# A change to a kernel

A Trainium2 kernel in Tile. Each change is traced through the code before it is run; then its result is given, and at the end why.

## The inputs

From the reference program:

~~~python
kernel_name = 'mk_macaron_d2_jaxref_r4_27bbb6'
~~~

The reference program's inputs, by name, type and shape:

~~~text
L0_attn_x: float32 [4, 1024, 256]
L0_attn_W: float32 [32, 256]
L0_attn_b: float32 [32]
L0_ffn_w_gate: float32 [704, 256]
L0_ffn_w_up: float32 [704, 256]
L0_ffn_w_down: float32 [256, 704]
L1_attn_w_attn: float32 [768, 256]
L1_attn_b_attn: float32 [768]
L1_attn_w_proj: float32 [256, 256]
L1_attn_b_proj: float32 [256]
L1_ffn_gate_w: float32 [256, 8]
L1_ffn_gate_b: float32 [8]
L1_ffn_sw1: float32 [1, 256, 512]
L1_ffn_sb1: float32 [1, 512]
L1_ffn_sw2: float32 [1, 256, 256]
L1_ffn_sb2: float32 [1, 256]
L1_ffn_rw1: float32 [8, 256, 512]
L1_ffn_rb1: float32 [8, 512]
L1_ffn_rw2: float32 [8, 256, 256]
L1_ffn_rb2: float32 [8, 256]
~~~

## The kernel

This version passes the check below. Parts that the changes do not touch are left out, as marked.

~~~python
import math
from contextlib import ExitStack, contextmanager
import concourse.bass as bass
import concourse.tile as tile
from concourse import mybir
from concourse._compat import with_exitstack
from concourse.masks import make_identity
F16 = mybir.dt.float16
BF16 = mybir.dt.bfloat16
F32 = mybir.dt.float32
I32 = mybir.dt.int32
U32 = mybir.dt.uint32
# ... lines 13 to 15 left out
PSUM = bass.MemoryType.PSUM
DRAM = bass.MemoryType.DRAM
P = 128
D = 256
B = 4
T = 1024
NT = T // P
I = 704
IH = I // 2
HD = 16
LK = 32
NF = 6
NE = 8
SL = 256
NJ = 2 * B * T // SL + NE - 1
RG = B * T
ROW = 2 * D + 16
WE = 4 * 2 * D + 4 * D
SX = 2.0 ** 11
SW = 2.0 ** 10
SB = 2.0 ** 12
# ... lines 37 to 42 stand in the diff
SY = 2.0 ** 8
NEG = -1e30
STEP_A = 5.5
LAST = 2
FRONT = 6
# ... lines 48 to 51 left out
class Lane:
# ... lines 53 to 58 left out
    def step(self, dt):
        self.credit = min(self.credit + dt, 2 * dt)
        while self.gens and self.credit > 0 and not self.held:
            r = next(self.gens[0], self)
            if r is self:
                self.gens.pop(0)
# ... lines 65 to 69 left out
    def finish(self, gen):
        while gen in self.gens:
            self.held = False
            for _ in self.gens.pop(0):
                pass
class LnSums:
    def __init__(self, kern, x, n, t0, tag):
        self.kern, self.nc, self.x, self.t0, self.tag = kern, kern.nc, x, t0, tag
        self.s, self.nm = kern.st([P, 2, n], tag + "lsum"), kern.st([P, n], tag + "nm")
    def dump(self):
        return self.kern.rows.tile([P, D], BF16, tag="rdump", name=self.kern.name("rdump"))
    def sums(self, tiles):
        for i in tiles:
            self.nc.scalar.activation(
                self.dump(), self.x[:, self.t0 + i], AF.Copy, accum_out=self.s[:, 0, i : i + 1]
# ... lines 85 to 93 left out
    def coef(self, scale):
# ... lines 95 to 98 left out
class Kern:
    def __init__(self, ctx, tc, ins, out):
        self.ctx, self.tc, self.nc, self.ins, self.out = ctx, tc, tc.nc, ins, out
# ... lines 102 to 104 left out
        self.dram = pool("dram", 1, space=DRAM)
        self.n = 0
    def name(self, s):
        self.n += 1
        return f"{s}_{self.n}"
# ... lines 110 to 113 left out
    def row_tiles(self, b):
        xs = self.rows.tile([P, NT, ROW], F16, tag="rxs", bufs=self.nrows, name=self.name("rxs"))
        xt = self.rows.tile([P, 4, T], F16, tag="rxt", bufs=2, name=self.name("rxt"))
        return xs, xt
    def st(self, shape, tag, dtype=F32, bufs=None):
        kw = {} if bufs is None else {"bufs": bufs}
        return self.small.tile(shape, dtype, tag=tag, name=self.name(tag), **kw)
# ... lines 121 to 124 left out
    def ln_coef(self, x, tiles, scale):
# ... lines 126 to 128 left out
        st = self.st([P, n, 6], "bst")
# ... lines 130 to 140 left out
    def ln_rstd(self, nm, var, scale, tag=""):
# ... lines 142 to 148 left out
        for _ in range(3):
# ... lines 150 to 157 left out
    def fp4_scale(self, src, pool, tag, scale, eng, v=None, bufs=1):
        nc = self.nc
        g, nb = src.shape[1], src.shape[3]
        st = lambda nm, dt=F32: pool.tile([P, g, nb], dt, tag=tag + nm, bufs=2, name=self.name(tag + nm))
        am, sc, iv, sh, sl = st("am"), st("sc"), st("iv"), st("sh", BF16), st("sl", F16)
# ... lines 163 to 168 left out
        nc.scalar.activation(m, v, AF.Abs, scale=QABS)
# ... lines 170 to 179 left out
        nc.vector.scalar_tensor_tensor(r, m, QONE, v, ALU.max, ALU.subtract, reverse1=True)
# ... lines 181 to 189 left out
    def ffn_weights(self, keep):
        nc, ins = self.nc, self.ins
        self.wgu = {}
        with self.tc.tile_pool(name="wprep", bufs=1) as wp:
            for nm in ("w_gate", "w_up"):
# ... lines 195 to 201 left out
                sc = self.fp4_scale(w.rearrange("p c (b j) -> p c j b", j=16), wp, "w4", SW, nc.vector, v, 2)
# ... lines 203 to 219 left out
            sc = self.fp4_scale(w.rearrange("p c (b j) -> p c j b", j=16), wp, "w4d", SW, nc.gpsimd, vv)
# ... lines 221 to 224 left out
    def ffn(self, pool, batches):
# ... lines 226 to 242 left out
        def p0(k):
# ... lines 244 to 246 left out
            for i in range(2):
                c = 2 * (q % 2) + i
                sc, bi = (a[:, c : c + 1] for a in stats[k // 2])
# ... lines 250 to 260 left out
        def p2(k):
            xt = xts.pop(k)
            h = hs[k] = pool.tile([P, 2, 16, I // 16], F32, tag="ah", bufs=3, name=self.name("ah"))
            for i in range(2):
                lhs = [(xt[:, 4 * i + c], xt[:, 4 * i + 2 + c]) for c in range(2)]
                ps = self.psum.tile([P, 3 * 512], F32, tag="gateup", bufs=2, name=self.name("gateup"))
# ... lines 267 to 282 left out
        def p4(k):
            ht = hts.pop(k)
            po = pos[k] = self.psum.tile([P, 2, D], F32, tag="down", bufs=1, name=self.name("down"))
# ... lines 286 to 291 left out
        def p5(k):
            x, q = self.x[batches[k // npair]], k % npair
            xt = x[:, 2 * q : 2 * q + 2]
# ... lines 295 to 351 left out
    def local_consts(self, bg):
        nc, ins = self.nc, self.ins
# ... lines 354 to 368 left out
    def local(self, b, pool):
        nc = self.nc
        x = self.x[b]
        xs, xt = self.row_tiles(b)
        yield from self.ln_split(xs, xt, x, True)
        ps = self.bank()[:, : NT * LK].rearrange("p (t k) -> p t k", k=LK)
# ... lines 375 to 411 left out
        for t in range(0, NT, 2):
            po = self.bank().rearrange("p (i d) -> p i d", i=2)
# ... lines 414 to 425 left out
    def moe_weights(self, bg):
        nc, ins, const = self.nc, self.ins, self.const
# ... lines 428 to 442 left out
        rows = b2d[:, :30].rearrange("i (r e) d -> i r e d", e=NE + 2)
# ... lines 444 to 455 left out
        nc.scalar.activation(h, t, AF.Copy, scale=SB2)
        nc.scalar.activation(t, t, AF.Copy, scale=SB2)
# ... lines 458 to 466 left out
    def splits(self, bg, jobs):
# ... lines 468 to 470 left out
        for i in range(n + 3):
# ... lines 472 to 481 left out
            if 1 <= i < n + 1:
                k = i - 1
                src, shape, scale, dst, store = jobs[k]
# ... lines 485 to 495 left out
    def moe_consts(self):
        nc, const = self.nc, self.const
        tile_ = lambda nm, shape, dt=F32: const.tile(shape, dt, name=nm)
        ints = lambda nm, shape: self.rows.tile(shape, I32, tag="int", bufs=1, name=nm)
        row = ints("rowi", [P, 1])
        nc.gpsimd.iota(row, pattern=[[0, 1]], base=0, channel_multiplier=1)
        self.rowf = tile_("rowf", [P, 1])
        nc.vector.tensor_copy(self.rowf, row)
        nc.vector.tensor_scalar(row, row, 31, None, ALU.bitwise_and)
        self.midrow = tile_("midrow", [P, 1])
        hi = tile_("midhi", [P, 1])
        nc.vector.tensor_scalar(self.midrow, row, 10.0, None, ALU.is_ge)
        nc.vector.tensor_scalar(hi, row, 20.0, None, ALU.is_lt)
# ... lines 509 to 515 left out
        self.pk = [tile_(f"pk{i}", [P, 2, B * NT]) for i in range(2)]
        self.cnt = [tile_(f"cnt{i}", [P, NE]) for i in range(2)]
        self.tei = tile_("tei", [P, NJ], I32)
        self.rowi = tile_("rowsi", [P, NJ], I32)
# ... lines 520 to 529 left out
        k = ints("tki", [P, B * NT])
        nc.gpsimd.iota(k, pattern=[[P, B * NT]], base=0, channel_multiplier=1)
        self.tokid = tile_("tokid", [P, B * NT])
# ... lines 533 to 538 left out
        nc.gpsimd.iota(k, pattern=[[SL, NJ], [P, 2]], base=2 * B * T, channel_multiplier=1)
# ... lines 540 to 542 left out
        nc.gpsimd.iota(k, pattern=[[RG, NE]], base=0, channel_multiplier=0)
        self.e0 = tile_("e0", [P, NE])
        nc.vector.tensor_copy(self.e0, k)
        self.ones = tile_("ones", [P, P], BF16)
        nc.gpsimd.memset(self.ones, 1.0)
        self.tri = tile_("tri", [P, P], BF16)
        nc.gpsimd.affine_select(
            self.tri, self.ones, pattern=[[1, P]], compare_op=ALU.is_gt, fill=0.0, base=0, channel_multiplier=-1
        )
        self.slots = [self.dram.tile([NE * RG, ROW], F16, name=f"slots{i}") for i in range(2)]
        for sl in self.slots:
            v = sl.rearrange("(e r) f -> r e f", e=NE)
            for h in range(SL // P):
                nc.scalar.dma_start(v[h * P : (h + 1) * P], self.zero)
        self.rout = self.dram.tile([2 * B * T + NJ * SL, D], F32, name="rout")
        self.rwd = self.dram.tile([P, NE, WE], F16, name="rwd")
        self.xtd = [self.dram.tile([P, 4, T], F16, name=f"xtd{b}") for b in range(B)]
        self.cwt = [tile_(f"cwt{b}", [P, 2, P], F16) for b in range(B)]
        self.sw = tile_("sw", [P, 1, WE], F16)
        self.gw = tile_("gw", [P, 2, 2, NE], F16)
        self.rb1 = tile_("rb1", [NE, 2 * D])
        self.sb1 = tile_("sb1", [P, 4])
        self.gb = tile_("gb", [P, NE])
        self.b2 = tile_("b2", [P, D], F16)
    def gate(self, m, b):
        nc, tc = self.nc, self.tc
        pool, slots, cnt = self.rows, self.slots[m], self.cnt[m]
# ... lines 570 to 577 stand in the diff
            nc.sync.dma_start(self.xtd[b], xt)
        ps = self.bank()[:, : NT * NE].rearrange("p (t e) -> p t e", e=NE)
        for t in range(NT):
            tk = slice(t * P, (t + 1) * P)
            self.mm3(
                ps[:, t],
                [(xt[:, k, tk], xt[:, 2 + k, tk]) for k in range(2)],
# ... lines 585 to 587 left out
        p1, p2 = self.pk[m][:, 0, s], self.pk[m][:, 1, s]
        o1, o2 = oh[:, 0], oh[:, 1]
        bc = lambda a: a.unsqueeze(2).to_broadcast((P, NT, NE))
        row = lambda a: a.unsqueeze(1).to_broadcast((P, NT, NE))
        r = self.st([P, NT], "crr")
        tmp = self.st([P, NT, NE], "ctmp")
        nc.vector.scalar_tensor_tensor(prob, ps, 1.0 / (SX * SW), row(self.gb), ALU.mult, ALU.add)
        nc.vector.tensor_reduce(r, prob, AX.X, ALU.max)
        nc.vector.tensor_tensor(prob, prob, bc(r), ALU.subtract)
# ... lines 597 to 601 left out
        for p_, o_ in ((p1, o1), (p2, o2)):
            nc.vector.tensor_reduce(p_, prob, AX.X, ALU.max)
            nc.vector.tensor_tensor(tmp, prob, bc(p_), ALU.is_equal)
            nc.vector.tensor_tensor(tmp, tmp, row(self.desc), ALU.mult)
            nc.vector.tensor_reduce(r, tmp, AX.X, ALU.max)
            nc.vector.tensor_tensor(o_, tmp, bc(r), ALU.is_equal)
            if o_ is o1:
# ... lines 609 to 614 stand in the diff
        tot = pf[:, 256 : 256 + NE]
        nc.tensor.matmul(pf[:, : NT * NE], self.tri, mask.rearrange("p t e -> p (t e)"), start=True, stop=False)
        for k in range(1, NT):
            nc.tensor.matmul(ps[:, k:], self.ones, mask[:, : NT - k], start=False, stop=k == NT - 1)
        for t in range(NT):
            nc.tensor.matmul(tot, self.ones, mask[:, t], start=t == 0, stop=t == NT - 1)
        base = self.st([P, NE], "cbase")
        pos = self.st([P, NT, NE], "cpos")
        slot = self.st([P, 2, NT], "cslot")
        sloti = self.st([P, 2, NT], "csloti", I32)
        nc.vector.tensor_tensor(base, cnt, self.e0, ALU.add)
        nc.vector.tensor_tensor(cnt, cnt, tot, ALU.add)
        nc.vector.tensor_tensor(pos, ps, row(base), ALU.add)
        sel = one([P, 2, NT, NE], "sel")
        nc.vector.tensor_tensor(sel, oh, pos.unsqueeze(1).to_broadcast((P, 2, NT, NE)), ALU.mult)
        nc.vector.tensor_reduce(slot, sel, AX.X, ALU.add)
        nc.vector.tensor_copy(sloti, slot)
        for k in range(2):
            for t in range(NT):
                ins = nc.gpsimd.indirect_dma_start(
                    slots, bass.IndirectOffsetOnAxis(ap=sloti[:, k, t : t + 1].bitcast(U32), axis=0), xs[:, t], None
                ).ins
                if b or k or t:
                    tc.declare_no_dep(ins, group=f"scatter{m}", reason="different rows")
                tc.add_to_no_dep_group(f"scatter{m}", ins)
        yield 2.0
        cw = self.st([P, NT, NE + 2], "ccw")
        nc.vector.memset(cw[:, :, NE:], 1.0)
        nc.vector.tensor_tensor(cw[:, :, :NE], o1, bc(p1), ALU.mult)
        nc.vector.tensor_tensor(tmp, o2, bc(p2), ALU.mult)
# ... lines 645 to 649 left out
        nc.vector.scalar_tensor_tensor(
            cq[:, :, 20 : 21 + NE], cw[:, :, : NE + 1], SCW, cq[:, :, : NE + 1], ALU.mult, ALU.subtract
# ... lines 652 to 654 left out
        self.gated[b] = xt[:, :2], xt[:, 2:]
        yield 1.0
    def shared(self, m, b, pool, xt=None):
        nc = self.nc
        cwt = self.cwt[b]
        if xt is None:
            xt = pool.tile([P, 4, T], F16, tag="cxt", bufs=1, name=self.name("cxt"))
            nc.sync.dma_start(xt, self.xtd[b])
            xt = xt[:, :2], xt[:, 2:]
# ... lines 664 to 666 left out
        for c in range(2):
            cs = slice(c * 4 * P, (c + 1) * 4 * P)
            ht = pool.tile([P, 2, 2, 4 * P], F16, tag="cht", bufs=1, name=self.name("cht"))
            for fc in range(2):
                ps = self.big()
                for ab in range(2):
                    fs = slice(ab * D + fc * P, ab * D + (fc + 1) * P)
                    self.mm3(
                        ps[:, ab],
                        [(wv[:, 0, k, fs], wv[:, 1, k, fs]) for k in range(2)],
                        [(xt[0][:, k, cs], xt[1][:, k, cs]) for k in range(2)],
                    )
                h = pool.tile([P, 4 * P], F32, tag="csh", bufs=1, name=self.name("csh"))
                nc.scalar.activation(h, ps[:, 0], AF.Silu, scale=1.0 / (SX * SW), bias=self.sb1[:, fc : fc + 1])
                yield 1.0
                nc.vector.scalar_tensor_tensor(h, ps[:, 1], self.sb1[:, 2 + fc : 3 + fc], h, ALU.add, ALU.mult)
                nc.scalar.activation(ht[:, 0, fc], h, AF.Copy, scale=SM / (SX * SW))
                yield 1.0
                nc.vector.scalar_tensor_tensor(ht[:, 1, fc], h, SM / (SX * SW), ht[:, 0, fc], ALU.mult, ALU.subtract)
                yield 2.0
            for i in range(0, 4, 2):
                t = 4 * c + i
                po = self.big()[:, :, :D]
                for r in range(2):
                    tk = slice((i + r) * P, (i + r + 1) * P)
                    self.mm3(
# ... lines 693 to 695 left out
                        last=False,
# ... lines 697 to 700 left out
                xt_ = self.x[b][:, t : t + 2]
                nc.vector.scalar_tensor_tensor(xt_, po, 0.5 / (SM * SW), xt_, ALU.mult, ALU.add)
                yield 1.0
    def slot_tiles(self, m, pool):
# ... lines 705 to 720 left out
        nc.vector.tensor_tensor(start, end, nt, ALU.subtract)
# ... lines 722 to 724 left out
        col = lambda a: a.unsqueeze(1).to_broadcast((P, NJ, NE))
        nc.vector.memset(past[:, :, :1], 1.0)
        nc.vector.tensor_tensor(
            past[:, :, 1:], col(end), self.jt.unsqueeze(2).to_broadcast((P, NJ, NE)), ALU.is_le
        )
        nc.vector.tensor_tensor(pick, past[:, :, :NE], past[:, :, 1:], ALU.subtract)
# ... lines 731 to 736 left out
        lo, r0, hi = one([P, NJ], "lo"), one([P, NJ], "r0"), picked["cnt"]
        nc.vector.tensor_tensor(lo, self.jt, picked["start"], ALU.subtract)
        nc.vector.tensor_scalar(lo, lo, float(SL), None, ALU.mult)
        nc.vector.tensor_scalar(r0, hi, -float(SL), 0.0, ALU.add, ALU.max)
        nc.vector.tensor_tensor(r0, r0, lo, ALU.min)
        row = one([P, NJ], "row")
        nc.vector.scalar_tensor_tensor(row, self.te, float(RG), r0, ALU.mult, ALU.add)
        nc.vector.tensor_copy(self.rowi, row)
# ... lines 745 to 750 left out
        nc.vector.tensor_scalar(self.bt[:, 2:], pb[:, 2:], SX * SW, None, ALU.mult)
        two = lambda a: a.unsqueeze(2).to_broadcast((P, NJ, 2))
        rk, v, w = one([P, NJ, 2], "rk"), self.valid, one([P, NJ, 2], "w")
        nc.vector.tensor_tensor(rk, two(r0), self.rank.unsqueeze(1).to_broadcast((P, NJ, 2)), ALU.add)
        nc.vector.tensor_tensor(v, rk, two(lo), ALU.is_ge)
        nc.vector.tensor_tensor(w, rk, two(hi), ALU.is_lt)
        nc.vector.tensor_tensor(v, v, w, ALU.mult)
        nc.vector.tensor_tensor(w, v, self.junk, ALU.mult)
        nc.vector.tensor_tensor(self.jv, self.junk, w, ALU.subtract)
    def routed(self, m, pool):
        nc, tc = self.nc, self.tc
        slots = self.slots[m]
        rw = self.rw
        DVE, SP = mybir.EngineType.DVE, mybir.EngineType.SP
        st = {}
        def load(j):
            r0 = nc.values_load(
                self.rowi[0:1, j : j + 1], engines=[SP], min_val=0, max_val=NE * RG - SL,
                skip_runtime_bounds_check_because="it starts SL rows before the end of a region at most",
            )
# ... lines 771 to 779 stand in the diff
            )
            w = pool.tile([P, WE], F16, tag="cwe", bufs=3, name=self.name("cwe"))
# ... lines 782 to 794 stand in the diff
                for ab in range(2):
                    fs = slice(ab * D + fc * P, ab * D + (fc + 1) * P)
                    self.mm3(
                        ps[:, fc, ab * SL : (ab + 1) * SL],
                        [(wv[:, 0, k, fs], wv[:, 1, k, fs]) for k in range(2)],
                        [(xt[:, k], xt[:, 2 + k]) for k in range(2)],
                    )
            h = pool.tile([P, 2, SL], F32, tag="crh", name=self.name("crh"))
            ht = pool.tile([P, 2, 2, SL], F16, tag="crt", name=self.name("crt"))
            for fc in range(2):
                nc.scalar.activation(
                    h[:, fc], ps[:, fc, :SL], AF.Silu, scale=1.0 / (SX * SW), bias=self.bt[:, fc, j : j + 1]
                )
                nc.vector.scalar_tensor_tensor(
                    h[:, fc], ps[:, fc, SL : 2 * SL], self.bt[:, 2 + fc, j : j + 1], h[:, fc], ALU.add, ALU.mult
# ... lines 810 to 818 stand in the diff
                tk = slice(i * P, (i + 1) * P)
                self.mm3(
                    po[:, i],
                    [(ht[:, 0, k, tk], ht[:, 1, k, tk]) for k in range(2)],
# ... lines 823 to 829 stand in the diff
                ).ins
# ... lines 831 to 836 stand in the diff
                load(j + 1)
            if j < NJ:
                first(j)
            if j:
                second(j - 1)
            yield
    def load_experts(self, es):
        for e in es:
# ... lines 845 to 871 stand in the diff
        jobs = []
        for nm, dst, n in (("w_attn", self.wa, 6), ("w_proj", self.wp, 2)):
            for c in range(n):
                def turn(q, dst=dst[:, :, c * P : (c + 1) * P]):
                    nc.sync.dma_start_transpose(dst, q.rearrange("p a d -> p (a d)"))
                jobs.append((ins["L1_attn_" + nm][c * P : (c + 1) * P], (P, D), SW, turn, None))
        yield from self.splits(bg, jobs)
    def attn_consts(self, bg):
        nc, ins, const = self.nc, self.ins, self.const
        self.wa = const.tile([P, 4, 3 * D], F16, name="wa")
        self.wp = const.tile([P, 4, D], F16, name="wp")
        ba = ins["L1_attn_b_attn"]
        self.bqk = const.tile([P, 4], F32, name="bqk")
        with nc.allow_non_contiguous_dma("a bias by the partition"):
            nc.scalar.dma_start(self.bqk, ba[: 2 * D].rearrange("(c p) -> p c", p=P))
        nc.vector.tensor_scalar(self.bqk[:, :2], self.bqk[:, :2], SQ, None, ALU.mult)
        nc.vector.tensor_scalar(self.bqk[:, 2:], self.bqk[:, 2:], SK, None, ALU.mult)
        self.bv = const.tile([P, D], F32, name="bv")
        nc.scalar.dma_start(self.bv, ba[2 * D :].unsqueeze(0).to_broadcast((P, D)))
        self.bp = const.tile([P, D], F32, name="bp")
        nc.scalar.dma_start(self.bp, ins["L1_attn_b_proj"].unsqueeze(0).to_broadcast((P, D)))
        self.identb = const.tile([P, P], BF16, name="identb")
        nc.vector.tensor_copy(self.identb, self.ident)
        odd = const.tile([P, 2], I32, name="oddi")
# ... lines 896 to 900 left out
        kp = self.rows.tile([P, 6, P], F32, tag="rxt", bufs=2, name="kprep")
        low, zero = kp[:, 0], kp[:, 1]
        nc.gpsimd.memset(low, NEG)
        nc.gpsimd.memset(zero, 0.0)
        for i, sg in enumerate((1, -1)):
            m, e = kp[:, 2 + i], kp[:, 4 + i]
            nc.gpsimd.affine_select(m, zero, pattern=[[-sg, P]], compare_op=ALU.is_ge, fill=NEG, base=0, channel_multiplier=sg)
# ... lines 908 to 911 left out
        self.qkd = [self.dram.tile([2, 2, D, T], F16, name=f"qkd{b}") for b in range(B)]
    def attention(self, pool, before):
        nc = self.nc
        NH = D // HD
        NS = 4
        rw = self.rw.rearrange("p e f -> p (e f)")
        arena = lambda i: rw[:, i * 2 * T : (i + 1) * 2 * T]
        qs = [arena(2 * i).rearrange("p (a t) -> p a t", a=2) for i in range(NS)]
        ks = [arena(2 * i + 1).rearrange("p (a t) -> p a t", a=2) for i in range(NS)]
        heads = lambda a: a.rearrange("p (t h d) -> p t h d", t=NT, d=32)
# ... lines 922 to 934 stand in the diff
                x = self.x[b]
                xs, xts[b] = self.row_tiles(b)
                for _ in range(4):
                    next(before, None)
                    yield
                yield from self.ln_split(xs, xts[b], x, False)
                nc.gpsimd.tensor_tensor(x, x, self.bp.unsqueeze(1).to_broadcast((P, NT, D)), ALU.add)
            xt = xts[b]
            for i in range(2):
                fc = 2 * i + e
                ps = self.big()
                for h in range(2):
                    hs = slice(h * 512, (h + 1) * 512)
                    fs = slice(fc * P, (fc + 1) * P)
                    self.mm3(
                        ps[:, h],
                        [(self.wa[:, c, fs], self.wa[:, 2 + c, fs]) for c in range(2)],
                        [(xt[:, c, hs], xt[:, 2 + c, hs]) for c in range(2)],
# ... lines 953 to 956 left out
                for o in (f, v(0)):
                    nc.scalar.activation(
                        o, ps, AF.Identity, scale=(SK if i else SQ) / (SX * SW), bias=self.bqk[:, fc : fc + 1]
                    )
                nc.vector.tensor_tensor(v(1), f, v(0), ALU.subtract)
                nc.sync.dma_start(self.qkd[b][i, :, e * P : (e + 1) * P].rearrange("a p t -> p a t"), q)
                yield
            ps = self.big()
            vs = slice(2 * D + e * P, 2 * D + (e + 1) * P)
            for t in range(NT):
                tk = slice(t * P, (t + 1) * P)
                self.mm3(
                    ps[:, t // 4, (t % 4) * P : (t % 4 + 1) * P],
                    [(xt[:, k, tk], xt[:, 2 + k, tk]) for k in range(2)],
                    [(self.wa[:, k, vs], self.wa[:, 2 + k, vs]) for k in range(2)],
                )
            for i in range(2):
                nc.vector.scalar_tensor_tensor(
                    va[(2 * b + e) % 3][:, 4 * i : 4 * i + 4, :, :HD],
                    ps[:, i].rearrange("p (t h d) -> p t h d", t=4, d=HD), 1.0 / (SX * SW),
                    self.bv[:, e * P : (e + 1) * P].rearrange("p (h d) -> p h d", d=HD).unsqueeze(1)
                    .to_broadcast((P, 4, NH // 2, HD)),
                    ALU.mult, ALU.add,
                )
            yield
        def stack(u):
            b, g = divmod(u, 4)
            for i, st in ((0, qs[u % NS]), (1, ks[u % NS])):
                src = self.qkd[b][i, :, g * 64 : (g + 1) * 64].rearrange("a (p s r) t -> a s r p t", s=2, r=HD)
                for s in range(2):
                    for j, a in enumerate(((0, 0, 1), (0, 1, 0))[i]):
                        o = 64 * s + HD * j
                        (nc.sync, nc.scalar)[i].dma_start(st[o : o + HD], src[a, s])
            yield
        def maxima(u):
            q, k = qs[u % NS], ks[u % NS]
            mx = pool.tile([P, 2, 2, 2, NT], F32, tag="dmx", name=self.name("dmx"))
            for t in range(NT):
                for p in range(2):
                    for c in range(1 + t // 4):
                        k0, k1 = 512 * c, min(512 * (c + 1), (t + 1) * P)
                        n = k1 - k0
                        ps = self.big()
                        for s in range(2):
                            o = 64 * s
                            last = k1 == (t + 1) * P
                            nc.tensor.matmul(
                                ps[:, s, :n], q[o : o + 3 * HD, p, t * P : (t + 1) * P],
                                k[o : o + 3 * HD, p, k0:k1], start=True, stop=not last,
                            )
                            if last:
                                nc.tensor.matmul(ps[:, s, n - P : n], self.identb, self.dmask[0], start=False, stop=True)
                        nc.vector.tensor_reduce(mx[:, c, :, p, t], ps[:, :, :n], AX.X, ALU.max)
                        yield n
            nc.vector.tensor_tensor(mx[:, 0, :, :, 4:], mx[:, 0, :, :, 4:], mx[:, 1, :, :, 4:], ALU.max)
            nc.vector.tensor_scalar(
# ... lines 1013 to 1019 stand in the diff
                    mt[16 * s : 16 * s + 16],
                )
        pend, late = [], []
        def products():
            po, kt, c0, pr, u, hf, last = pend.pop(0)
            b, g = divmod(u, 4)
            for i in range(4):
                v = va[(2 * b + g // 2) % 3][:, kt, 4 * (g % 2) + i]
                nc.tensor.matmul(
                    po[32 * i : 32 * i + 32, c0:], v, pr[i // 2][:, i % 2, : 512 - c0],
                    start=kt == 0, stop=last, tile_position=(0, 32 * i),
                )
            if last:
                o = pool.tile([P, 512], F32, tag="dpo", bufs=1, name=self.name("dpo"))
                nc.vector.tensor_copy(o, po)
                late.append([2, o, b, g, hf])
        def finish():
# ... lines 1037 to 1040 left out
            _, o, b, g, hf = late.pop(0)
# ... lines 1042 to 1047 left out
            iv = self.st([P, 4, 4], "div")
            nc.vector.reciprocal(iv, trh[:, :, :, HD])
            yf = pool.tile([P, 4, 4, HD], F32, tag="dyf", name=self.name("dyf"))
            nc.vector.tensor_tensor(yf, trh[:, :, :, :HD], iv.unsqueeze(3).to_broadcast((P, 4, 4, HD)), ALU.mult)
            yv = lambda a: ys[b][:, 4 * hf : 4 * hf + 4, a, 64 * g : 64 * g + 64]
            yff = yf.rearrange("p t h d -> p t (h d)")
            nc.vector.tensor_scalar(yv(0), yff, SY, None, ALU.mult)
            nc.vector.scalar_tensor_tensor(yv(1), yff, SY, yv(0), ALU.mult, ALU.subtract)
        def back(u):
            q, k = qs[u % NS], ks[u % NS]
            for hf in range(2):
                po = self.bank()
                nk = 4 * hf + 4
                for kt in range(nk):
                    q0 = max(512 * hf, kt * P)
                    c0 = q0 - 512 * hf
                    n = 512 - c0
                    pr = []
                    for p in range(2):
                        ps = self.big()
                        for s in range(2):
                            o = 64 * s
                            diag = kt >= 4 * hf
                            nc.tensor.matmul(
                                ps[:, s, :n], k[o : o + 3 * HD + 1, p, kt * P : (kt + 1) * P],
                                q[o : o + 3 * HD + 1, p, q0 : 512 * (hf + 1)], start=True, stop=not diag,
                            )
                            if diag:
                                nc.tensor.matmul(ps[:, s, :P], self.identb, self.dmask[1], start=False, stop=True)
                        pt = pool.tile([P, 2, 512], F32, tag="dpt", bufs=3, name=self.name("dpt"))
                        nc.scalar.activation(pt[:, :, :n], ps[:, :, :n], AF.Exp, scale=1.0 / (4 * SQ * SK))
                        pr.append(pt)
                        if p == 0:
# ... lines 1081 to 1084 left out
                    pend.append((po, kt, c0, pr, u, hf, kt == nk - 1))
                    yield n
        def project(b):
            x, y = self.x[b], ys[b]
            for t in range(NT):
                yt = pool.tile([P, 4, P], F16, tag="dyt", name=self.name("dyt"))
                nc.sync.dma_start_transpose(yt, y[:, t].rearrange("p a d -> p (a d)"))
                po = self.bank()[:, :D]
                self.mm3(
                    po,
# ... lines 1095 to 1097 left out
                nc.vector.scalar_tensor_tensor(x[:, t], po, 1.0 / (SY * SW), x[:, t], ALU.mult, ALU.add)
                yield
        nu = 4 * B
        cols = 2 * P * NT * (NT + 1) // 2
        jobs = []
        for u in range(nu):
            b, g = divmod(u, 4)
# ... lines 1105 to 1114 left out
        def advance(pos):
            for j in list(jobs):
                gen, a, z, n, _, b = j
# ... lines 1118 to 1123 left out
                if pos >= z:
                    for _ in gen:
# ... lines 1126 to 1134 left out
        for u in range(nu):
            at = 0
            for n in back(u):
                at += n
                advance(u + at / cols)
                yield done.pop() if done else None
# ... lines 1141 to 1144 left out
        while jobs:
            pos += 0.05
            advance(pos)
            yield done.pop() if done else None
    def mixture(self, m, lane, rest):
        with self.tc.tile_pool(name=self.name("c"), bufs=2, reuse_waits="tile") as wk:
            def fill(bs):
                for b in bs:
                    yield from self.shared(m, b, wk, None if b in self.kept[m] else self.gated[b])
            first = fill(((2, 0), (0, 1))[m])
            while lane.gens:
                lane.release()
                lane.step(4.0)
                for _ in range(2):
                    next(first, None)
                next(rest, None)
            self.slot_tiles(m, wk)
            for g in (first, self.routed(m, wk)):
                for _ in g:
                    next(rest, None)
            for _ in rest:
# ... lines 1166 to 1173 stand in the diff
        pool = lambda name, bufs=1: tc.tile_pool(name=self.name(name), bufs=bufs, reuse_waits="tile")
        @contextmanager
        def psum(banks):
            with tc.tile_pool(name=self.name("psum"), bufs=1, space=PSUM, reuse_waits="tile") as self.psum:
# ... lines 1178 to 1180 left out
        def rows(n):
            with pool("rows") as self.rows:
                self.nrows = n
                yield
        xin = self.ins["L0_attn_x"]
        self.x = [self.const.tile([P, NT, D], F32, name=f"x{b}") for b in range(B)]
# ... lines 1187 to 1192 left out
        def prepare(bg):
            self.zero = self.rows.tile([P, NT, ROW], F16, tag="rxs", bufs=2, name="zero")
            nc.gpsimd.memset(self.zero, 0.0)
# ... lines 1196 to 1202 left out
        with rows(2):
            with pool("fw") as fw:
                self.ffn_weights(fw)
                for b in range(1, B):
                    load(b)
                with pool("bg") as bg, pool("ab", 2) as wk, psum(1):
                    back = prepare(bg)
                    lane = Lane()
                    last = {}
                    for k in self.ffn(wk, list(range(B)) * 2):
                        if k is not None:
                            b, q = divmod(k + FRONT, npair)
                            if q == 0 and B <= b < 2 * B:
                                lane.finish(last[b - B])
                            b, q = divmod(k - 4, npair)
                            if b >= 0 and q == 1:
                                if b < B:
                                    last[b] = self.local(b, wk)
                                    lane.add(last[b])
                                else:
                                    lane.add(self.gate(0, b - B))
                            if q == 3:
                                lane.release()
                            for _ in range(2 if k >= 0 else 0):
                                next(back, None)
                        lane.step(STEP_A)
                    for _ in back:
                        pass
            with pool("rw") as rwp, psum(2):
                self.rw = rwp.tile([P, NE, WE], F16, name="rw")
# ... lines 1233 to 1237 left out
        with rows(1), pool("rw") as rwp, psum(2):
            self.rw = rwp.tile([P, NE, WE], F16, name="rw2")
            if len(stages) > 4:
                with pool("d", 2) as wk:
                    lane = Lane()
                    arena = lambda i: self.rw.rearrange("p e f -> p (e f)")[:, i * 2 * T : (i + 1) * 2 * T]
                    for b in (1, 3):
                        if b == 3:
                            xt = [arena(i).rearrange("p (a t) -> p a t", a=2) for i in (4, 6)]
                        else:
                            xt = self.rows.tile([P, 4, T], F16, tag="rxt", bufs=2, name=self.name("cxt"))
                            xt = xt[:, :2], xt[:, 2:]
# ... lines 1250 to 1256 stand in the diff
                                break
                        lane.release()
                        lane.step(STEP_D)
            elif len(stages) > 3:
                with pool("y") as wk:
# ... lines 1262 to 1268 stand in the diff
        if len(stages) in (3, 5):
            for b in range(B):
                nc.sync.dma_start(self.out[b].rearrange("(n p) d -> p n d", p=P), self.x[b])
_INS = [
# ... lines 1273 to 1278 left out
def kernel_body(ctx: ExitStack, tc: tile.TileContext, ins, out, stages="ABACDC"):
    Kern(ctx, tc, ins, out).run(stages)
_OUTS = [((B, T, D), "float32")]
# ... lines 1282 to 1299 left out
~~~

## The check

Each version is built for the chip and then run in the instruction-level simulator with its race detector on. The run must end, and the outputs must be finite and agree with the reference within bounds. A version can fail by a data race, a semaphore race, a deadlock, NaN or inf, wrong values, a read of memory that it has not written, or a refusal by the build. The simulator fills memory that was never written with NaN and refuses most reads of bytes that still belong to an earlier tile. Tile gives a tile its slot at its first write; tiles of one tag take their slots in the order in which the code first writes them, while other ready work may be reordered; a deadlock over slots is found when the kernel is built. The race detector takes semaphore waits and drains, with what follows from them, as order. Queue order serves between TensorE's matmuls and transposes, except in the row-tile case below; on another engine it does not order a compute instruction's write after an earlier compute instruction's read, whatever the distance. It also counts as data races, when nothing orders them, two engines on one PSUM bank and 32-partition quadrant, reads included; two matmuls from different row tiles of one tiling mode into one bank and quadrant; and two Pool instructions in which different Q7 cores both read or both write the same 16 partitions, the cores being counted from each operand's start partition. A wait on an engine's compute instruction covers its earlier compute instructions. Most reads of SBUF or PSUM bytes last written under another tensor's name are refused, padding included.

## Change 1, to the kernel above

~~~diff
--- before.py
+++ after.py
@@ -37,6 +37,7 @@
 SM = 2.0 ** 4
 SCW = 2.0 ** 8
 SB2 = SM * SW / SCW
+SHARE = 0.5 / (SM * SW)
 SH = 2.0 ** 6
 SQ = 2.0 ** 2 / 4
 SK = 2.0 ** 6
@@ -570,8 +571,8 @@
         xs, xt = self.row_tiles(b)
         one = lambda shape, nm, dt=F32: pool.tile(shape, dt, tag="c" + nm, name=self.name("c" + nm))
         prob, oh, mask = one([P, NT, NE], "pr"), one([P, 2, NT, NE], "oh"), one([P, NT, NE], "mask", BF16)
-        id_ = xs[:, :, 2 * D : 2 * D + 4].bitcast(F32)
-        nc.gpsimd.memset(xs[:, :, 2 * D + 4 :], 0.0)
+        id_ = xs[:, :, 2 * D : 2 * D + 8].bitcast(F32)
+        nc.gpsimd.memset(xs[:, :, 2 * D + 8 :], 0.0)
         nc.gpsimd.tensor_copy(id_[:, :, 0], self.tokid[:, b * NT : (b + 1) * NT])
         yield from self.ln_split(xs, xt, self.x[b], m == 0)
         if b in self.kept[m]:
@@ -609,6 +610,9 @@
                 nc.vector.scalar_tensor_tensor(prob, o1, -2.0, prob, ALU.mult, ALU.add)
                 nc.vector.tensor_scalar(id_[:, :, 1], r, -1.0, float(NE), ALU.mult, ALU.add)
         nc.vector.tensor_tensor(mask, o1, o2, ALU.add)
+        nc.gpsimd.tensor_scalar(id_[:, :, 2], p1, SHARE, None, ALU.mult)
+        nc.gpsimd.tensor_tensor(r, p2, p1, ALU.subtract)
+        nc.gpsimd.tensor_scalar(id_[:, :, 3], r, SHARE, None, ALU.mult)
         yield 5.0
         pf = self.bank()
         ps = pf[:, : NT * NE].rearrange("p (t e) -> p t e", e=NE)
@@ -771,9 +775,9 @@
             rows = slots[bass.ds(r0, SL)]
             xt = pool.tile([P, 4, SL], F16, tag="crx", bufs=3, name=self.name("crx"))
             nc.sync.dma_start_transpose(xt, rows[:, : 2 * D])
-            id_ = pool.tile([P, 2, 2], F32, tag="cid", bufs=3, name=self.name("cid"))
-            with nc.allow_non_contiguous_dma("two numbers of each row"):
-                nc.sync.dma_start(id_, rows.rearrange("(h p) f -> p h f", p=P)[:, :, 2 * D : 2 * D + 4].bitcast(F32))
+            id_ = pool.tile([P, 2, 4], F32, tag="cid", bufs=3, name=self.name("cid"))
+            with nc.allow_non_contiguous_dma("four numbers of each row"):
+                nc.sync.dma_start(id_, rows.rearrange("(h p) f -> p h f", p=P)[:, :, 2 * D : 2 * D + 8].bitcast(F32))
             ev = nc.values_load(
                 self.tei[0:1, j : j + 1], engines=[DVE], min_val=0, max_val=NE - 1,
                 skip_runtime_bounds_check_because="an expert's number",
@@ -782,13 +786,16 @@
             nc.vector.tensor_copy(w, rw[:, bass.ds(ev, 1)].rearrange("p o f -> p (o f)"))
             ids = pool.tile([P, 2], I32, tag="cids", bufs=3, name=self.name("cids"))
             idf = self.st([P, 2], "cidf")
+            sc = self.st([P, 2], "csc", bufs=3)
             nc.vector.tensor_scalar(idf, id_[:, :, 1], self.te[:, j : j + 1], None, ALU.not_equal)
+            nc.vector.tensor_tensor(sc, idf, id_[:, :, 3], ALU.mult)
+            nc.vector.tensor_tensor(sc, sc, id_[:, :, 2], ALU.add)
             nc.vector.scalar_tensor_tensor(idf, idf, float(B * T), id_[:, :, 0], ALU.mult, ALU.add)
             nc.vector.tensor_tensor(idf, idf, self.valid[:, j], ALU.mult)
             nc.vector.tensor_tensor(ids, idf, self.jv[:, j], ALU.add)
-            st[j] = xt, w, ids
+            st[j] = xt, w, ids, sc
         def first(j):
-            xt, w, ids = st[j]
+            xt, w, ids, sc = st[j]
             wv = w[:, : 4 * 2 * D].rearrange("p (a k f) -> p a k f", a=2, k=2)
             ps = self.big()
             for fc in range(2):
@@ -810,9 +817,9 @@
                 )
             nc.scalar.activation(ht[:, 0], h, AF.Copy, scale=SM / (SX * SW))
             nc.vector.scalar_tensor_tensor(ht[:, 1], h, SM / (SX * SW), ht[:, 0], ALU.mult, ALU.subtract)
-            st[j] = ht, w, ids
+            st[j] = ht, w, ids, sc
         def second(j):
-            ht, w, ids = st.pop(j)
+            ht, w, ids, sc = st.pop(j)
             w2 = w[:, 4 * 2 * D :].rearrange("p (a k f) -> p a k f", a=2, k=2)
             po = self.bank().rearrange("p (h d) -> p h d", h=2)
             for i in range(2):
@@ -823,7 +830,8 @@
                     [(w2[:, 0, k], w2[:, 1, k]) for k in range(2)],
                 )
             o = pool.tile([P, 2, D], F32, tag="cro", bufs=3, name=self.name("cro"))
-            nc.scalar.activation(o, po, AF.Copy, scale=1.0 / (SM * SW))
+            for i in range(2):
+                nc.scalar.activation(o[:, i], po[:, i], AF.Copy, scale=sc[:, i : i + 1])
             for i in range(2):
                 ins = nc.gpsimd.indirect_dma_start(
                     self.rout, bass.IndirectOffsetOnAxis(ap=ids[:, i : i + 1].bitcast(U32), axis=0), o[:, i], None
@@ -831,6 +839,7 @@
                 if j or i:
                     tc.declare_no_dep(ins, group=f"rout{m}", reason="different rows")
                 tc.add_to_no_dep_group(f"rout{m}", ins)
+            self.scattered = ins
         load(0)
         for j in range(NJ + 1):
             if j + 1 < NJ:
@@ -845,27 +854,20 @@
             with self.tc.issue_after(self.pace):
                 self.nc.sync.dma_start(self.rw[:, e], self.rwd[:, e])
             yield
-    def combine(self, m, pool, out=None):
+    def combine(self, n, buf, out=None):
         nc = self.nc
-        pk = self.pk[m]
-        nc.vector.tensor_scalar(pk, pk, 0.5, None, ALU.mult)
-        for t in range(0, B * NT, 2):
-            y = pool.tile([P, 2, 2, D], F32, tag="cy", bufs=2, name=self.name("cy"))
+        for t in range(0, B * NT, n):
+            y = buf(t // n)
             for k in range(2):
                 r0 = k * B * T + t * P
-                nc.sync.dma_start(y[:, k], self.rout[r0 : r0 + 2 * P].rearrange("(i p) d -> p i d", p=P))
-            for i in range(2):
-                b, tb = divmod(t + i, NT)
-                xt_ = self.x[b][:, tb]
-                for k in range(2):
-                    nc.vector.scalar_tensor_tensor(
-                        xt_, y[:, k, i], pk[:, k, t + i : t + i + 1], xt_, ALU.mult, ALU.add
-                    )
+                with self.tc.issue_after(self.pace):
+                    nc.sync.dma_start(y[:, k], self.rout[r0 : r0 + n * P].rearrange("(i p) d -> p i d", p=P))
+            b, tb = divmod(t, NT)
+            xt = self.x[b][:, tb : tb + n]
+            nc.vector.tensor_tensor(y[:, 0], y[:, 0], y[:, 1], ALU.add)
+            nc.vector.tensor_tensor(xt, xt, y[:, 0], ALU.add)
             if out is not None:
-                b, tb = divmod(t, NT)
-                nc.scalar.dma_start(
-                    out[b].rearrange("(n p) d -> p n d", p=P)[:, tb : tb + 2], self.x[b][:, tb : tb + 2]
-                )
+                nc.scalar.dma_start(out[b].rearrange("(n p) d -> p n d", p=P)[:, tb : tb + n], xt)
             yield
     def attn_weights(self, bg):
         nc, ins = self.nc, self.ins
@@ -922,13 +924,14 @@
         va = [heads(rw[:, (2 * NS + 2 * i) * 2 * T : (2 * NS + 2 * i + 2) * 2 * T].bitcast(F32)) for i in range(2)]
         va.insert(1, pool.tile([P, NT, NH // 2, 32], F32, bufs=1, name=self.name("dva")))
         mxn = [pool.tile([P, P], F16, bufs=1, name=self.name("dmn")) for i in range(2)]
-        for k in ks:
-            nc.gpsimd.memset(k, SQ * SK * 4.0)
-        for k in mxn:
-            nc.gpsimd.memset(k, 0.0)
-        for v in va:
-            nc.gpsimd.memset(v, 0.0)
-            nc.gpsimd.memset(v[:, :, :, HD : HD + 1], 1.0)
+        with self.tc.issue_after(self.scattered):
+            for i in range(NS):
+                nc.gpsimd.memset(ks[i], SQ * SK * 4.0)
+                if i < 3:
+                    nc.gpsimd.memset(va[i], 0.0)
+                    nc.gpsimd.memset(va[i][:, :, :, HD : HD + 1], 1.0)
+            for k in mxn:
+                nc.gpsimd.memset(k, 0.0)
         ys, xts = {}, {}
         def prep(b, e):
             if e == 0:
@@ -1013,7 +1016,7 @@
                 mxn[u % 2][:, : 4 * NT], mx[:, 0].rearrange("p s q t -> p (s q t)"), -1.0 / (4 * SQ * SK), None, ALU.mult
             )
             mt = pool.tile([P, P], F16, tag="dmt", name=self.name("dmt"))
-            nc.sync.dma_start_transpose(mt.unsqueeze(1), mxn[u % 2])
+            self.pace = nc.sync.dma_start_transpose(mt.unsqueeze(1), mxn[u % 2]).ins
             for s in range(2):
                 nc.sync.dma_start(
                     q[64 * s + 3 * HD : 64 * s + 3 * HD + 1].rearrange("o p (t q) -> o (p t) q", q=P),
@@ -1166,8 +1169,10 @@
                 pass
             if m == 1:
                 first = fill((2, 3))
-                for _ in self.combine(1, wk, self.out):
-                    for _ in range(5):
+                rw = self.rw.rearrange("p e f -> p (e f)").bitcast(F32)
+                buf = lambda i: rw[:, i % 6 * 8 * D : (i % 6 + 1) * 8 * D].rearrange("p (k n d) -> p k n d", k=2, n=4)
+                for _ in self.combine(4, buf, self.out):
+                    for _ in range(10):
                         next(first, None)
     def run(self, stages):
         nc, tc = self.nc, self.tc
@@ -1250,7 +1255,8 @@
                         for i in range(2):
                             nc.sync.dma_start(xt[i], self.xtd[b][:, 2 * i : 2 * i + 2])
                         lane.add(self.shared(0, b, wk, xt))
-                    for b in self.attention(wk, self.combine(0, wk)):
+                    buf = lambda i: wk.tile([P, 2, 2, D], F32, tag="cy", bufs=2, name=self.name("cy"))
+                    for b in self.attention(wk, self.combine(2, buf)):
                         if b is not None:
                             lane.add(self.gate(1, b))
                             if b == B - 1:
@@ -1262,7 +1268,8 @@
                     for b in (1, 3):
                         for _ in self.shared(0, b, wk):
                             pass
-                    for _ in self.combine(0, wk, self.out):
+                    buf = lambda i: wk.tile([P, 2, 2, D], F32, tag="cy", bufs=2, name=self.name("cy"))
+                    for _ in self.combine(2, buf, self.out):
                         pass
             if len(stages) > 5:
                 self.mixture(1, lane, iter(()))
~~~

### Trace

**Step 1. The diff, hunk by hunk.**
- Constant `SHARE = 0.5 / (SM * SW)`.
- `gate`: `id_` widens to `2 * D : 2 * D + 8`, the memset starts at `2 * D + 8`, and three Pool instructions write `id_[:, :, 2]`, `r`, `id_[:, :, 3]`.
- `routed`: `cid` becomes `[P, 2, 4]`; new tile `sc`, tag `csc`, `bufs=3`; `st[j]` carries four items; the `po` evacuation is split in two with a per-partition scale; `self.scattered` is set.
- `combine(n, buf, out)`: no `pk`, loads under `issue_after(self.pace)`, two adds.
- `attention`: memsets reordered under `issue_after(self.scattered)`; `self.pace` is set at the `mt` transpose.
- `mixture`: buffers become views of `self.rw`, n = 4, ten fill steps. `run`: `buf` lambdas with tag `cy`.

**Step 2. Row layout.** `ROW` = 528 halves. Columns 512 to 519 hold four floats and 520 to 527 are zeroed, so all 528 are written: 0 to 511 by `ln_split`, which is unseen. The row pitch is 1056 bytes and the offset 1024 bytes, both multiples of 4, so the F32 view is aligned. Float 0 is written by Pool, float 1 by VectorE when `o_ is o1`, floats 2 and 3 by the new lines. The scatter reads `xs[:, t]` only after them in program order, so Tile draws the dependency.

**Step 3. The Pool instructions.** Are the operands legal? `p1`, `p2` are views of `pk`, `r` is a small tile, `id_` lies in `rows`; all are SBUF, so the Trainium skill's ban on GpSimd touching PSUM does not bite. `r` was last read by `nc.vector.tensor_tensor(o_, tmp, bc(r), ALU.is_equal)` for o2, and its reader for `id_[:, :, 1]` came earlier. Pool overwrites it across engines, which Tile tracks. All three start at the same partition, so each Q7 core reads only what it wrote itself.

**Step 4. Are p1 and p2 the final weights there?** Both are reduced in the loop above, and the later `bc(p1)`, `bc(p2)` products for `cw` use the same values unaltered. The old `combine` used `pk * 0.5`. Lines 645 to 649 are unseen, but the printed users agree.

**Step 5. Bit patterns.** `SHARE` = 0.5/16384 = 2^-15, so the mantissa of a probability passes unchanged and its low 16 bits are arbitrary. Read as F16, about one in 32 has an all-ones exponent. Token numbers up to 4095 left at most 0xF000 in the low half, which was never such a pattern. Does this put NaN into arithmetic? The scatter copies F16 to F16 without a cast, the transpose takes `rows[:, : 2 * D]` only, and the loader bitcasts to F32 before reading. No arithmetic sees the halves. Whether the simulator inspects a copied F16 word is not printed and the Trainium skill does not say; this stays a residual risk.

**Step 6. Scale selection.** `idf` is 0 when the row's first expert equals `te[j]`, else 1. Then `sc` = idf·(p2−p1)·SHARE + p1·SHARE, which is p1 or p2 times 0.5/(SM·SW). The product and the add run before `idf` is overwritten by `scalar_tensor_tensor(idf, ...)`. The old path gave 1/(SM·SW) times 0.5·p, the same. Padding rows hold zeros from `self.zero`, written over the first 256 rows of every region, and `r0 + 256` reaches at most max(cnt, 256). So no unwritten float is loaded.

**Step 7. Slots of `csc`.** Trip 0: `load(0)`, `load(1)`, `first(0)`. Trip 1: `load(2)`, `first(1)`, `second(0)`. Three are alive and there are three slots. Trip 2: `load(3)` reuses slot 0 after `second(0)` has been emitted. With NJ = 39, trip 38 runs no load and `second(37)`; trip 39 runs `second(38)`. No circular wait arises. `cid` is consumed in `load` alone.

**Step 8. Evacuation.** `po` is 2·256 floats, one bank. ScalarE reads each half with `scale=sc[:, i : i + 1]`, a `[128,1]` operand. The Trainium skill's ScalarE page allows scale as a per-partition pointer operand. Both halves of `o` are written before their scatters. `sc` comes from VectorE and the wait is Tile's.

**Step 9. `combine(2, ...)` in attention.** Each `prep(b, 0)` takes four steps: t = 0, 2, 4, 6 for b = 0, and 24 to 30 for b = 3. `r0 = k * 4096 + t * 128`, 256 rows, shape [P, 2, 256] into `y[:, k]`. `xt` is `x[b][:, tb : tb + 2]`. The adds match shapes, and the in-place operands overlap exactly, at the same addresses. `x` receives both shares before the yield, hence before `ln_split`.

Is `self.pace` defined at the first trip? `load_experts` already used it, but its first assignment lies in left-out lines. A later one is the SP transpose in `maxima`, always emitted earlier than the load it delays. The edges run backwards only, and that transpose depends on nothing in a later `cy` tile, so no cycle is formed.

**Step 10. Attention memsets.** i = 0 to 3 covers four `ks`; i < 3 covers all three `va`, including the inserted pool tile. Ones follow zeros per `va`, as required. The `mxn` memsets remain before any transpose. `self.scattered` is a Pool instruction from mixture 0, and the memsets are Pool too; it depends on nothing in attention, so the edge cannot close a loop.

**Step 11. `combine(4, ...)` over `rw`.** 8·3072 halves = 12288 floats; a buffer is 8·256 = 2048 floats, and six make 12288, exact. t = 0 uses slot 0, t = 20 slot 5, t = 24 slot 0 again, t = 28 slot 1. Is the overwrite ordered after `nc.vector.tensor_copy(w, rw[:, bass.ds(ev, 1)]...)`? It is the same tile, `rw2`, so Tile records the read and the load waits for VectorE; a runtime index has to count for the whole range, as it must against the loads in `load_experts`. The `y` reads are of bytes written by the same tile's DMA, so the name rule holds.

**Step 12. Is `x` complete when sent out?** `fill((0, 1))` is drained before `routed`. For b = 2 the output starts at step 4, after 4·10 = 40 fill steps. Shared work takes 2·(2·3 + 2) = 16 printed yields per batch, 32 for batches 2 and 3. Forty covers both, and the former pace also gave 8·5 = 40 there. The ScalarE-queue store reads `x` after the add by a tracked dependency.

**Step 13. Weighing.** No printed line yields a fault. The riskiest new access is the DMA into the `rw` views after runtime-indexed reads, closed by both being accesses to the one tile `rw2`. Arbitrary F16 patterns in the scattered rows come second, with a small chance of a NaN report; the unseen first assignment of `self.pace` comes third. The forecast is a pass.

Verdict before the run: it passes the check (chance of passing: 77 in 100).

### Result

The version produced NaN or inf.

~~~text
NonfiniteError: rxs_949_4774 has 7 nan elements, 0.01035748106060606%
~~~

## Trying a fix

Step 5 named this risk. The message's 7 of 67584 elements (128 × 528) are one scattered `xs[:, t]`, in tile rxs_949_4774; 256 arbitrary low halves at one in 32 predict eight. A repair must carry each weight as finite F16 halves while keeping its precision.

~~~diff
--- before.py
+++ after.py
@@ -38,5 +38,5 @@
 SCW = 2.0 ** 8
 SB2 = SM * SW / SCW
-SHARE = 0.5 / (SM * SW)
+SHARE = 0.5 / (SM * SW * SCW)
 SH = 2.0 ** 6
 SQ = 2.0 ** 2 / 4
@@ -611,7 +611,8 @@
                 nc.vector.tensor_scalar(id_[:, :, 1], r, -1.0, float(NE), ALU.mult, ALU.add)
         nc.vector.tensor_tensor(mask, o1, o2, ALU.add)
-        nc.gpsimd.tensor_scalar(id_[:, :, 2], p1, SHARE, None, ALU.mult)
-        nc.gpsimd.tensor_tensor(r, p2, p1, ALU.subtract)
-        nc.gpsimd.tensor_scalar(id_[:, :, 3], r, SHARE, None, ALU.mult)
+        for k, p_ in enumerate((p1, p2)):
+            h = 2 * D + 4 + 2 * k
+            nc.vector.tensor_scalar(xs[:, :, h], p_, SCW, None, ALU.mult)
+            nc.vector.scalar_tensor_tensor(xs[:, :, h + 1], p_, SCW, xs[:, :, h], ALU.mult, ALU.subtract)
         yield 5.0
         pf = self.bank()
@@ -787,8 +788,13 @@
             ids = pool.tile([P, 2], I32, tag="cids", bufs=3, name=self.name("cids"))
             idf = self.st([P, 2], "cidf")
-            sc = self.st([P, 2], "csc", bufs=3)
+            pair = self.st([P, 2, 2], "csc", bufs=3)
+            halves = id_[:, :, 2:].bitcast(F16).rearrange("p h (k a) -> p a k h", a=2)
+            nc.vector.tensor_tensor(pair, halves[:, 0], halves[:, 1], ALU.add)
+            sc = pair[:, 1]
+            nc.vector.tensor_tensor(sc, sc, pair[:, 0], ALU.subtract)
             nc.vector.tensor_scalar(idf, id_[:, :, 1], self.te[:, j : j + 1], None, ALU.not_equal)
-            nc.vector.tensor_tensor(sc, idf, id_[:, :, 3], ALU.mult)
-            nc.vector.tensor_tensor(sc, sc, id_[:, :, 2], ALU.add)
+            nc.vector.tensor_tensor(sc, idf, sc, ALU.mult)
+            nc.vector.tensor_tensor(sc, sc, pair[:, 0], ALU.add)
+            nc.vector.tensor_scalar(sc, sc, SHARE, None, ALU.mult)
             nc.vector.scalar_tensor_tensor(idf, idf, float(B * T), id_[:, :, 0], ALU.mult, ALU.add)
             nc.vector.tensor_tensor(idf, idf, self.valid[:, j], ALU.mult)
~~~

Each weight times 256 becomes an F16 value and an F16 remainder, both finite, and the F32 view of two finite halves is finite too. Their sum keeps about 22 bits, and `SHARE` removes the 256. The `csc` tile grows from 8 to 16 bytes, within one 32-byte pad. The new risks are the bitcast view of `cid`, rounding, and a fault in the new `combine` or its ordering that the NaN hid; they weigh less than the cure. Chance of passing: 82 in 100.

The patched version passed the check.

The run confirms that finite F16 halves end the NaN report and that the new `combine` passes; not run on a chip. The patch only quiets the check: the same shares arrive, up to rounding. It gives up the three Pool instructions and some mantissa bits. "A repair must carry each weight as finite F16 halves" is false: a scatter under an F32 view would move the same bytes, and a pair of finite F16 values is never an F32 NaN. That variant was not run. That weight times 256 fits F16 rests on left-out lines.

## Why change 1 failed

The deciding rule is read from the message's element count, which fits one scattered `xs[:, t]` counted in F16: the simulator tests a copied operand in the dtype of the view through which it is read. Before the change only token and expert numbers stood there: the low halves of token numbers have at most their top four bits set, and expert numbers have zero low halves. Likely only the checker objects: the Trainium skill's DMA page makes a cast a matter of differing dtypes and a copy a memcpy; both sides were F16, and `load` reads the shares as F32. Not run on a chip.

The trace in hindsight. Step 5 reached the cause and then let it go. It answered "No arithmetic sees the halves", left a test of copied words as "a residual risk", and step 13 called it "a small chance of a NaN report". The weighing assumed that most likely only arithmetic is checked, though the check's failure list names "NaN or inf" without limiting it to arithmetic. Step 13's "No printed line yields a fault" is false: the printed lines that write `id_[:, :, 2]` and `id_[:, :, 3]`, with the scatter of `xs[:, t]`, yield it. Step 3's "each Q7 core reads only what it wrote itself" is false as well, since VectorE wrote `p1` and `p2`; the failure did not turn on it.

Step 5 had the rate but not the count of halves. With about 8 bad patterns expected in each scatter, and 2·`NT` scatters per batch, a finite run was practically impossible once operands are tested at their F16 dtype. The step also noted that the old rows never held such a pattern, which was the very protection the change removed; that should have ranked the scatter as the riskiest access instead of the `rw` views. The patched version passed with those views unchanged.

To carry over. When a change packs F32 values into columns that a DMA moves as F16, ask whether any half, low or high, can have an all-ones exponent. The simulator reads such a half as NaN or inf even in a plain copy, so check the dtype declared on the moving views.
